# A change to a kernel

A Trainium2 kernel in raw Bass. Each change is traced through the code before it is run; then its result is given, and at the end why.

## The kernel

This version passes the check below. Parts that the changes do not touch are left out, as marked.

~~~python
from collections import namedtuple
from contextlib import ExitStack
import concourse.bass as bass
from concourse import mybir
F32 = mybir.dt.float32
F32R = mybir.dt.float32r
BF16 = mybir.dt.bfloat16
I32 = mybir.dt.int32
ALU = mybir.AluOpType
ACT = mybir.ActivationFunctionType
AX = mybir.AxisListType.X
P = 128
GROUP = 4
# ... lines 14 to 23 stand in the diff
    T = B * N
    NT = T // P
    NG = NT // GROUP
    KD = D // P
    HEADS = 16
    HD = D // HEADS
    HID = fc_w.shape[1]
    KM = HID // P
    E = b_switch.shape[0]
    CAP = int(CAP_FACTOR * T / E)
    SLOTS = E * CAP
    ST = CAP // P
    EH = w1.shape[2]
    KE = EH // P
    PAIRS = KE // 2
    GT = GROUP * P
    NOWHERE = 1 << 16
    SETS = P // 8
    BATCH = 4 * GROUP
    BATCHES = NT // BATCH
    assert KD == 2 and HEADS * HD == D and KE % 2 == 0 and ST == 2
    x_rows = x_in.rearrange("b n d -> (b n) d")
    out_rows = out.rearrange("b n d -> (b n) d")
    table = nc.dram_tensor("table", [SLOTS, 2], F32).ap()
# ... lines 48 to 50 left out
    with ExitStack() as ctx:
        def sem(name):
            return ctx.enter_context(nc.semaphore(name))
        def sems(name, n):
            return [sem(f"{name}{i}") for i in range(n)]
        def tile(stack, name, shape, dt=F32):
            return stack.enter_context(nc.sbuf_tensor(name, shape, dt))
        def tiles(stack, name, n, shape, dt=F32):
            return [tile(stack, f"{name}{i}", shape, dt) for i in range(n)]
        def f32(ap):
            return ap.bitcast(F32)
# ... lines 62 to 72 left out
        col_rows = E * KE + KM + 4 * KD
        cols = tile(ctx, "cols", [P, col_rows])
        C_FCB = E * KE
# ... lines 76 to 102 left out
        s_mean, s_centred = sem("switch_mean"), sem("switch_centred")
        s_ast, s_art = sem("a_stats"), sem("a_roots")
        s_aturn, s_axt = sem("a_turned"), sem("a_xt_made")
        s_alog, s_alge, s_alt = sem("a_logits"), sem("a_logits_out"), sem("a_logits_turned")
        s_apick, s_aseen, s_acount = sem("a_picked"), sem("a_seen"), sem("a_counted")
        s_aexp, s_adisp, s_amark = sem("a_exped"), sem("a_dispatched"), sem("a_marked")
        s_parts = sem("a_parts")
        s_aslot = sem("a_slotted")
        s_atab, s_apass, s_amade, s_astored = (
            sem("a_slots_made"), sem("a_pass_factors"), sem("a_passed"), sem("a_stored"))
        s_piece = sems("piece_loaded", 4)
        s_shift, s_shifted = sem("last_row_spread"), sem("qkv_rows_shifted")
        s_whigh = sem("middle_high_made")
        s_wlow = sem("middle_low_made")
        s_bstat, s_broot, s_bturn, s_bfeat = sem("b_stats"), sem("b_roots"), sem("b_turned"), sem("b_features")
        s_blog, s_blge, s_blt = sem("b_logits"), sem("b_logits_out"), sem("b_logits_turned")
        s_bpick, s_bexp, s_bseen, s_bcount = sem("b_picked"), sem("b_exped"), sem("b_seen"), sem("b_counted")
        s_bdisp, s_bident, s_bfac, s_bmade = sem("b_dispatched"), sem("b_numbered"), sem("b_factors"), sem("b_passed")
# ... lines 121 to 127 stand in the diff
        def weight_buffers(stack, name):
            raw = tile(stack, f"{name}_raw", [P, KD, EH])
            w2s = tiles(stack, f"{name}_w2", 2, [P, KE, D])
            w1s = [tiles(stack, f"{name}_w1{b}", 2, [P, KD, EH], F32R) for b in range(2)]
            return raw, w1s, w2s
# ... lines 133 to 138 stand in the diff
            else:
                table = None
                slot = tile(stack, f"{n}_slot", [P, E * ST, 1], I32)[:]
                scale = tile(stack, f"{n}_scale", [P, E * ST, 1])[:]
            buf = ExpertBufs(
                table=table, slot=slot, scale=scale,
                token=tile(stack, f"{n}_token", [P, E * ST], I32),
                rows=tiles(stack, f"{n}_rows", 3, [P, ST, D]),
                unit=tiles(stack, f"{n}_unit", 2, [P, ST, D]),
                stat=tiles(stack, f"{n}_stat", 2, [P, ST, 6]),
                mean_var=tiles(stack, f"{n}_mv", 2, [P, ST, 2]),
# ... lines 150 to 157 stand in the diff
            xa = experts(phase, "a", 0, None, x_rows, mid_rows)
            small_a = tile(phase, "ra_small", [P, 9, NT])
            mv_a = tile(phase, "ra_mv", [P, NT, 2])
            fold_q = tile(phase, "fold_q", [P, 3, KD, 3])
            bias_q = tile(phase, "bias_q", [3, D])
            bias_q_parts = tiles(phase, "bias_q_part", 2, [3, D], F32R)
            rstd_a = tile(phase, "ra_rstd", [P, NT])
            with ExitStack() as inner:
                piece_raw = tiles(inner, "piece_raw", 2, [P, KM * D])
            xt_a = [rows[:, s].rearrange("p (k t) -> p k t", k=KD) for rows in xa.buf.rows + xa.buf.unit[0:1]
                    for s in range(ST)]
            lgt_a = tiles(phase, "ra_lgt", 2, [P, P])
            stat_a = tile(phase, "ra_stat", [P, NT, 6])
            lg_a = tile(phase, "ra_lg", [P, NT, E])
            lgb_a = tile(phase, "ra_lgb", [P, NT, E])
            sub_a = tile(phase, "ra_sub", [P, NT, E])
            mask_a = tile(phase, "ra_mask", [P, NT, E])
            hot_a = tile(phase, "ra_hot", [P, NT, E], BF16)
# ... lines 176 to 181 left out
            mark_a = tiles(phase, "ra_mark", MARKS, [P, CAP], BF16)
# ... lines 183 to 188 left out
            place_i = tile(phase, "ra_place_i", [P, CAP], I32)
            place = tile(phase, "ra_place", [P, CAP], BF16)
# ... lines 191 to 234 left out
        with ExitStack() as phase:
            xb = experts(phase, "b", 1, table, late_rows, out_rows)
# ... lines 237 to 259 left out
        def group_at(s, first):
            g, t = divmod(s - first, GROUP)
# ... lines 262 to 267 left out
        def turned_at(s, half):
            found = []
            for n in range((NG - 1) * GROUP):
                g, i = divmod(n, GROUP)
# ... lines 272 to 275 left out
        def passed_at(s):
            g, half = divmod(s - 20, GROUP)
# ... lines 278 to 282 left out
        def issue_keys(engine, n, t):
            i, rows = n % 2, slice(n * P, (n + 1) * P)
            engine.dma_start(keys[i][t * HEADS:(t + 1) * HEADS, :, t * HD:(t + 1) * HD],
                             qkv_rows[1, rows, :].rearrange(
                                 "(s t) (h d) -> t h s d", t=8, h=HEADS)[t]).then_inc(s_kvin[i], 16)
        def issue_queries(engine, n, t):
            i, rows = n % 2, slice(n * P, (n + 1) * P)
            engine.dma_start(queries[i][t * HD:(t + 1) * HD, :, t * HEADS:(t + 1) * HEADS],
                             qkv_rows[0, rows, :].rearrange(
# ... lines 292 to 304 left out
        def ln_column(i, k):
            return cols[:, C_LN + i * KD + k:C_LN + i * KD + k + 1]
        FOLD = 4
        SHIFTED = 3 * KD
        last_row = small_a[:, 0:4].rearrange("p a t -> p (a t)")
        shift_of = [bank[6][:, 0:D], bank[6][:, D:2 * D], bank[7][:, 0:D]]
        def chunks_through(i):
            return sum(c[0] <= i for c in chunks)
        def piece_view(i):
            _, n, parts = pieces[i]
            return piece_raw[i % 2][:, 0:n * (parts[-1][1] + parts[-1][2])].rearrange("p (k n) -> p k n", k=n)
        def piece_cut(i, w, k, c, given):
            cut = w[:, k, c:c + D]
            if i == 0 and c == 0:
                return cut.rearrange("p (h d) -> p d h", h=HEADS) if given else cut.rearrange("p (d h) -> p d h", d=HD)
            return cut
        block = ctx.enter_context(nc.Block())
        @block.sync
        def _(sp):
# ... lines 324 to 334 stand in the diff
                sp.wait_ge(s_bmade, n + 2)
                sp.dma_start(out_rows[n * P:(n + 2) * P, :].rearrange("(t p) d -> p t d", p=P),
                             pass_b[:, n % GROUP:n % GROUP + 2]).then_inc(s_bstored[n // 2 % 2], 16)
            def store_in_place(n):
                g, first = n // GROUP, n % (2 * GROUP)
                sp.wait_ge(s_bplace[g % 2], n % GROUP + 2)
                sp.dma_start(out_rows[n * P:(n + 2) * P, :].rearrange("(t p) d -> p t d", p=P),
                             x2[:, first:first + 2]).then_inc(s_bstored[n // 2 % 2], 16)
            def load_x(g):
                sp.dma_start(x_all[:, g * GROUP:(g + 1) * GROUP],
                             x_rows[g * GT:(g + 1) * GT, :].rearrange("(t p) d -> p t d", p=P)).then_inc(
                    s_x[GROUP + g - 1], 16)
            def store_quad(g):
                sp.wait_ge(s_amade, (g + 1) * GROUP)
                sp.dma_start(mid_rows[g * GT:(g + 1) * GT, :].rearrange("(t p) d -> p t d", p=P),
                             x_all[:, g * GROUP:(g + 1) * GROUP]).then_inc(s_astored, 16)
            for n in range(GROUP):
                sp.dma_start(x_all[:, n:n + 1],
                             x_rows[n * P:(n + 1) * P, :].rearrange("(t p) d -> p t d", p=P)).then_inc(s_x[n], 16)
# ... lines 354 to 358 left out
            sp.dma_start(table.rearrange("(p c) r -> p c r", p=P), blank[:]).then_inc(s_blank, 16)
            col_parts = [(b1.rearrange("e (m p) -> (e m) p", p=P), E * KE),
# ... lines 361 to 381 left out
            def read_table(ex):
                sp.dma_start(ex.buf.table[:], ex.slots.rearrange("(c p) r -> p c r", p=P)).then_inc(ex.sem.table, 16)
# ... lines 384 to 391 left out
            for u in range(E * PAIRS):
                x, j = divmod(u, PAIRS)
# ... lines 394 to 413 left out
            def store_grids(n):
                i, rows = n % 2, slice(n * P, (n + 1) * P)
                sp.wait_ge(s_feat, n + 1)
                sp.wait_ge(s_val, n + 1)
                sp.dma_start(qkv_rows[:, rows, :].rearrange("c p d -> p c d"),
                             feats[i][:].rearrange("p (c d) -> p c d", c=3)).then_inc(s_grid[i], 16)
            def load_keys(n):
                i, rows = n % 2, slice(n * P, (n + 1) * P)
# ... lines 422 to 426 left out
                sp.dma_start(values[i][:, :, 0:HD], qkv_rows[2, rows, :].rearrange(
# ... lines 428 to 442 left out
            sp.wait_ge(xa.sem.down, E * PAIRS)
# ... lines 444 to 476 left out
            for u in range((E - 2) * PAIRS):
                x, j = divmod(u, PAIRS)
# ... lines 479 to 482 left out
        def _(pool):
# ... lines 484 to 498 left out
            pool.iota(place_i[:], pattern=[[1, CAP]], base=1, channel_multiplier=0).then_inc(s_pool_const, 1)
# ... lines 500 to 518 left out
            def send(n):
                g, i = divmod(n, GROUP)
# ... lines 521 to 523 left out
                pool.indirect_dma_start(
                    table, bass.IndirectOffsetOnAxis(ap=dest_b[g % 2][:, i:i + 1], axis=0),
                    entry_b[g % 2][:, i], None, bounds_check=SLOTS - 1, oob_is_err=False).then_inc(s_bsent[g % 2], 16)
            def load_rows(x, ex):
                buf, token = ex.buf.rows[x % 3], ex.buf.token
                if x >= ex.first + 3:
                    pool.wait_ge(ex.sem.fin, (x - 2) * ST)
                for s in range(ST):
                    c = (x - ex.first) * ST + s
                    if c == 0:
                        pool.wait_ge(ex.sem.token, ex.end // E)
                    pool.indirect_dma_start(
                        buf[:, s], None, ex.source,
                        bass.IndirectOffsetOnAxis(ap=token[:, c:c + 1], axis=0)).then_inc(ex.sem.rows[x % 3][s], 16)
            def root_rows(x, ex):
                mv, rs = ex.buf.mean_var[x % 2], ex.buf.rstd[x % 2]
                pool.wait_ge(ex.sem.stat, 2 * ST * (x + 1))
                if x >= ex.first + 2:
                    pool.wait_ge(ex.sem.unit, ST * (x - 1))
# ... lines 543 to 545 left out
            def send_rows(x, ex):
                if x == 0:
                    pool.wait_ge(s_astored, 16 * NG)
                for s in range(ST):
                    c = x * ST + s
                    pool.wait_ge(ex.sem.fin, c + 1)
                    pool.indirect_dma_start(
                        ex.target, bass.IndirectOffsetOnAxis(ap=ex.buf.slot[:, c - ex.first * ST], axis=0),
                        ex.buf.fin[c % 4][:], None, bounds_check=T - 1,
                        oob_is_err=False).then_inc(ex.sem.sent[c % 4], 16)
            def run_experts(ex, between=None):
# ... lines 557 to 560 left out
                for u in range(ex.first * PAIRS, ex.end * PAIRS + 2):
                    x, j = divmod(u, PAIRS)
                    if j == 0 and x + 1 < ex.end:
                        root_rows(x + 1, ex)
                    if u >= ex.first * PAIRS + 2:
                        px, pj = divmod(u - 2, PAIRS)
                        if pj == PAIRS - 1:
                            send_rows(px, ex)
                            if px + 3 < ex.end:
# ... lines 570 to 578 left out
            def pass_factors(b):
                these = slice(b * BATCH, (b + 1) * BATCH)
# ... lines 581 to 608 left out
            def root(st, stat, rs, n):
                pool.wait_ge(stat, 2 * (n + 1))
# ... lines 611 to 613 left out
            def low_hidden(g, m):
                u = g * KM + m
                pool.wait_ge(s_hid, 2 * (u + 1))
                if u >= 3:
                    pool.wait_ge(s_down, u - 2)
                pool.tensor_tensor(hids[1][u % 3][:], hid[u % 2][:], f32(hids[0][u % 3][:]),
                                   ALU.subtract).then_inc(s_hidl, 1)
            for i in range(4):
                pool.wait_ge(xa.sem.sent[i], 16 * (E * ST // 4))
            pool.wait_ge(xa.sem.down, E * PAIRS)
            pool.wait_ge(s_wlow, len(chunks))
            pool.wait_ge(s_folded, 2)
            for s in range(MID_STEPS):
                g_up, j_up = divmod(s - 10, GROUP)
                if 0 <= g_up < NG:
                    low_hidden(g_up, 2 * j_up)
# ... lines 630 to 647 left out
                if 0 <= g_up < NG:
                    low_hidden(g_up, 2 * j_up + 1)
# ... lines 650 to 668 left out
        def _(act):
            def features(n, src):
# ... lines 671 to 673 left out
                act.copy(feat[n % GROUP][:], src[:, 0:D].rearrange("p (k t) -> p k t", k=KD)).then_inc(s_bfeat, 1)
            def logits_out_b(g, src):
                act.wait_ge(s_blog, g + 1)
                if g >= 1:
                    act.wait_ge(s_blt, g)
                act.copy(lgt_b[:], src[:, 0:P]).then_inc(s_blge, 1)
            def soften(g):
                act.wait_ge(s_bpick, 7 * g + 4)
                if g >= 2:
                    act.wait_ge(s_bdisp, 9 * (g - 2) + 2)
                act.activation(ex_b[g % 2][:], sub_b[g % 2][:], ACT.Exp).then_inc(s_bexp, 1)
            def identify(g):
                if g >= 2:
                    act.wait_ge(s_bsent[g % 2], 64 * (g // 2))
                act.copy(entry_b[g % 2][:, :, 0].bitcast(I32), token_id[:, g * GROUP:(g + 1) * GROUP]).then_inc(s_bident, 1)
            def high_weights(x, ex, c):
                cut = (slice(None), slice(None), slice(c * 2 * P, (c + 1) * 2 * P))
                act.wait_ge(ex.sem.got1[c], 16 * (x + 1))
# ... lines 692 to 697 stand in the diff
                if x >= ex.first + 2:
                    act.wait_ge(ex.sem.up, (x - 1) * PAIRS)
                act.copy(ex.buf.xts[x % 2][0][:], src).then_inc(ex.sem.xt, 1)
            def relus(x, j, ex):
                u = x * PAIRS + j
                dst = bank[u % 2]
                for i in range(2):
                    m = (x - ex.first) * KE + 2 * j + i
                    bias = cols[:, m:m + 1]
                    if i == 0:
                        act.wait_ge(ex.sem.up, u + 1)
                    if i == 0 and u >= ex.first * PAIRS + 4:
# ... lines 710 to 715 stand in the diff
                    x, j = divmod(u, PAIRS)
                    if x < ex.end:
                        relus(x, j, ex)
                        if j == 2 and x + 1 < ex.end:
                            turn_rows(x + 1, ex)
                    if x + 1 < ex.end:
                        high_weights(x + 1, ex, j)
                    if x < ex.end and between:
                        between(u)
            def turned_rows(n):
                act.wait_ge(s_aturn, n + 1)
                if n >= 8:
                    act.wait_ge(s_alog, n // GROUP - 1)
                act.copy(xt_a[n % 8], bank[n % 3][:, 0:D].rearrange("p (k t) -> p k t", k=KD)).then_inc(s_axt, 1)
            def logits_out(g):
                act.wait_ge(s_alog, g + 1)
                if g >= 2:
                    act.wait_ge(s_alt, g - 1)
                act.copy(lgt_a[g % 2][:], bank[4][:, 0:P]).then_inc(s_alge, 1)
            def soften_a(b):
                these = slice(b * BATCH, (b + 1) * BATCH)
                act.wait_ge(s_apick, 7 * b + 4)
                act.activation(ex_a[:, these], sub_a[:, these], ACT.Exp).then_inc(s_aexp, 1)
            def pass_rows(g):
                for n in range(g * GROUP, (g + 1) * GROUP):
                    if n % BATCH == 0:
                        act.wait_ge(s_apass, 4 * (n // BATCH + 1))
                    act.activation(x_all[:, n], x_all[:, n], ACT.Identity, bias=small_a[:, 7, n:n + 1],
                                   scale=small_a[:, 8, n:n + 1]).then_inc(s_amade, 1)
# ... lines 745 to 757 left out
            act.copy(cols[:], bank[2][:, 0:col_rows]).then_inc(s_cols, 1)
# ... lines 759 to 762 left out
            def middle_weights(u):
                if LATE <= u < LATE + len(chunks):
# ... lines 765 to 770 left out
                    if i in LN_OF:
                        act.activation(high, given, ACT.Identity, scale=ln_column(LN_OF[i], k)).then_inc(s_whigh, 1)
                    else:
                        act.copy(high, given).then_inc(s_whigh, 1)
            run_experts(xa, middle_weights)
            def turn_zn(n):
# ... lines 777 to 779 left out
                act.copy(xnts[0][n % 2][:], bank[B_TURN][:, 0:D].rearrange("p (k t) -> p k t", k=KD)).then_inc(s_xnh, 1)
            def turn_h(n):
                g, t = divmod(n, GROUP)
# ... lines 783 to 785 left out
                act.copy(hnts[0][g % 2][:, :, t * P:(t + 1) * P],
                         bank[B_TURN][:, 0:D].rearrange("p (k t) -> p k t", k=KD)).then_inc(s_hnh, 1)
            def qkv(n):
# ... lines 789 to 792 left out
                act.activation(soft, bank[B_QK][:], ACT.Relu, scale=-1.0).then_inc(s_soft, 1)
                act.wait_ge(s_soft, 2 * n + 1)
                act.activation(soft, soft, ACT.Exp, scale=-1.0).then_inc(s_soft, 1)
                act.wait_ge(s_vv, n + 1)
                act.copy(feats[n % 2][:, 2 * D:3 * D], bank[B_V][:, 0:D]).then_inc(s_val, 1)
# ... lines 798 to 803 left out
            def copy_kvt(n):
# ... lines 805 to 807 left out
                act.copy(kvt[:], bank[B_ATT][:].rearrange("p (i c) -> p i c", i=4)).then_inc(s_kvt, 1)
# ... lines 809 to 824 left out
            for s in range(MID_STEPS):
# ... lines 826 to 829 left out
                g_up, j_up = divmod(s - 10, GROUP)
# ... lines 831 to 836 left out
                if at(s, 5) is not None:
# ... lines 838 to 841 left out
                    act.copy(ots[0][n % 2][:], bank[B_KV][:, 0:D]).then_inc(s_o, 1)
# ... lines 843 to 879 left out
            for n in range(PASSED_IN_STEPS, (NG - 1) * GROUP):
                g, i = divmod(n, GROUP)
# ... lines 882 to 884 left out
                act.activation(row, row, ACT.Identity, bias=fac_b[g % 2][:, 2, i:i + 1],
                               scale=fac_b[g % 2][:, 3, i:i + 1]).then_inc(s_bplace[g % 2], 1)
# ... lines 887 to 895 left out
        def _(dve):
# ... lines 897 to 907 left out
            def choose(g, src):
# ... lines 909 to 920 left out
                dve.tensor_tensor(sub_b[g % 2][:], lg_b[:], best[:, 0].unsqueeze(2).broadcast_to(wide), ALU.subtract).then_inc(s_bpick, 1)
# ... lines 922 to 943 left out
            def dispatch(g):
# ... lines 945 to 952 left out
                dve.tensor_scalar(sm[:, 1], sm[:, 0], float(CAP), float(NOWHERE), ALU.is_gt, ALU.mult).then_inc(s_bdisp, 1)
                dve.scalar_tensor_tensor(out=sm[:, 2], in0=best[:, 1], scalar=float(-CAP), in1=sm[:, 0],
# ... lines 955 to 961 left out
                dve.scalar_tensor_tensor(out=dest[:], in0=sm[:, 2], scalar=float(CAP * E - 1), in1=sm[:, 1],
# ... lines 963 to 974 left out
                dve.wait_ge(s_bfac, 4 * g + 2)
                dve.tensor_scalar(shift, wm, -1.0, None, ALU.mult).then_inc(s_bfac, 1)
            def passed_in_place(n):
                g, i = divmod(n, GROUP)
                dve.wait_ge(s_bfac, 4 * (g + 1))
                dve.wait_ge(s_bturn, n + 1)
                dve.wait_ge(s_x2s[g % 2], 16 * (g // 2 + 1))
                row = x2[:, n % (2 * GROUP)]
                dve.tensor_scalar(row, row, fac_b[g % 2][:, 3, i:i + 1], fac_b[g % 2][:, 2, i:i + 1], ALU.mult,
                                  ALU.add).then_inc(s_bplace[g % 2], 1)
            def passed(n):
                g, i = divmod(n, GROUP)
                if i == 0:
                    dve.wait_ge(s_bfac, 4 * (g + 1))
                if n >= GROUP:
                    dve.wait_ge(s_bstored[n // 2 % 2], 16 * (n // GROUP))
                dve.tensor_scalar(pass_b[:, n % GROUP], x2[:, n % (2 * GROUP)], fac_b[g % 2][:, 3, i:i + 1],
                                  fac_b[g % 2][:, 2, i:i + 1], ALU.mult, ALU.add).then_inc(s_bmade, 1)
# ... lines 993 to 1000 stand in the diff
                for s in range(ST):
                    dve.wait_ge(ex.sem.rows[x % 3][s], 16 * (x // 3 + 1))
                    dve.bn_stats(st[:, s], buf[:, s]).then_inc(ex.sem.stat, 1)
                    if s == 0 and meanwhile:
                        meanwhile(0, PAIRS // 2)
                for s in range(ST):
                    dve.wait_ge(ex.sem.stat, 2 * ST * x + s + 1)
                    dve.bn_aggr(mv[:, s], st[:, s]).then_inc(ex.sem.stat, 1)
                for s in range(ST):
                    if s == 0:
                        dve.wait_ge(ex.sem.root, 2 * (x + 1))
                    if s == 0 and x >= ex.first + 2:
                        dve.wait_ge(ex.sem.turned, x - 1)
                    dve.tensor_scalar(unit[:, s], buf[:, s], mv[:, s, 0:1], rs[:, s:s + 1], ALU.subtract,
                                      ALU.mult).then_inc(ex.sem.unit, 1)
                if meanwhile:
                    meanwhile(PAIRS // 2, PAIRS)
            def low_rows(x, ex):
                hi, lo = ex.buf.xts[x % 2]
                dve.wait_ge(ex.sem.xt, x + 1)
                dve.tensor_tensor(lo[:], bank[4][:].rearrange("p (k c) -> p k c", k=KD), f32(hi[:]),
                                  ALU.subtract).then_inc(ex.sem.xtl, 1)
            def finish(x, ex):
                dst, buf = bank[2 + x % 2], ex.buf.rows[x % 3]
                for s in range(ST):
                    c = x * ST + s
                    if s == 0:
                        dve.wait_ge(ex.sem.down, (x + 1) * PAIRS)
                    if c >= ex.first * ST + 4:
                        dve.wait_ge(ex.sem.sent[c % 4], 16 * (c // 4))
                    dve.scalar_tensor_tensor(out=ex.buf.fin[c % 4][:], in0=dst[:, s * D:(s + 1) * D],
                                             scalar=ex.buf.scale[:, c - ex.first * ST], in1=buf[:, s], op0=ALU.mult,
                                             op1=ALU.add).then_inc(ex.sem.fin, 1)
            def run_experts(ex, between=None, meanwhile=None):
                if ex.slots is None:
                    dve.wait_ge(s_atab, 3)
                else:
                    dve.wait_ge(ex.sem.table, 16)
                dve.tensor_scalar(ex.buf.token[:], ex.buf.slot[:, :, 0], T - 1, None, ALU.min).then_inc(ex.sem.token, 1)
                if ex.slots is None:
                    dve.tensor_reduce(scale_a, found[:, :, 2:PARTS], AX, ALU.add).then_inc(s_atab, 1)
                    middle_biases()
                    dve.wait_ge(s_atab, 4)
                norm_rows(ex.first, ex, meanwhile)
# ... lines 1045 to 1050 stand in the diff
                        if j == 2 and x + 1 < ex.end:
                            low_rows(x + 1, ex)
                    if u >= ex.first * PAIRS + 2:
                        px, pj = divmod(u - 2, PAIRS)
                        if pj == PAIRS - 1:
                            finish(px, ex)
                    if x + 1 < ex.end:
                        low_weights(x + 1, ex, j)
                    if x < ex.end and between:
                        between(u)
            dve.memset(ones_bf[:], 1.0).then_inc(s_dve_const, 1)
            dve.memset(f32(ones_two[:]), 0.0).then_inc(s_dve_const, 1)
            dve.memset(centred[:], 0.0).then_inc(s_centred, 1)
            dve.memset(mean_mat[:], 1.0 / D).then_inc(s_centred, 1)
            dve.memset(seen_a[:, 0], 0.0).then_inc(s_aseen, 1)
            wide = [P, BATCH, E]
            def stats_a(g):
                for n in range(g * GROUP, (g + 1) * GROUP):
                    if g == 0:
# ... lines 1070 to 1076 left out
            def choose_a(b):
                these, step = slice(b * BATCH, (b + 1) * BATCH), 7 * b
# ... lines 1079 to 1091 left out
                dve.tensor_tensor(sub_a[:, these], lgb_a[:, these], best.unsqueeze(2).broadcast_to(wide),
                                  ALU.subtract).then_inc(s_apick, 1)
# ... lines 1094 to 1107 left out
            def factors_a(b):
                these, step = slice(b * BATCH, (b + 1) * BATCH), 11 * b
# ... lines 1110 to 1122 left out
                dve.tensor_tensor(rest_a[:, these], fields_a[:, these, 1], parts_a[:, these, 2],
                                  ALU.subtract).then_inc(s_adisp, 1)
# ... lines 1125 to 1127 left out
                dve.tensor_tensor(parts_a[:, these, 4], rest_a[:, these], parts_a[:, these, 3],
                                  ALU.subtract).then_inc(s_adisp, 1)
# ... lines 1130 to 1135 left out
            def marks_a(b):
                these, step = slice(b * BATCH, (b + 1) * BATCH), 11 * b
# ... lines 1138 to 1149 left out
            def middle_biases():
# ... lines 1151 to 1156 left out
                dve.tensor_tensor(low[:], bias_raw[:], f32(high[:]), ALU.subtract).then_inc(s_bias_split, 1)
# ... lines 1158 to 1160 left out
                dve.tensor_tensor(low_q, by_dim, f32(high_q), ALU.subtract).then_inc(s_bias_split, 1)
                dve.tensor_copy(bias_q[:], bias_raw[0:3, :]).then_inc(s_bias_split, 1)
            for g in range(NG):
                stats_a(g)
                if g == 0:
                    dve.wait_ge(s_mean, 1)
                    dve.tensor_tensor(centred[:, :, 0:E], switch_w[:], bank[7][:, 0:E].unsqueeze(1).broadcast_to([P, KD, E]),
                                      ALU.subtract).then_inc(s_centred, 1)
# ... lines 1169 to 1176 left out
                    dve.tensor_tensor(parts_a[:, :, 1], fields_a[:, :, 0], parts_a[:, :, 0], ALU.subtract).then_inc(s_parts, 1)
# ... lines 1178 to 1184 left out
            slot_a, scale_a = xa.buf.slot[:, :, 0], xa.buf.scale[:, :, 0]
# ... lines 1186 to 1192 left out
            def middle_weights(u):
                if LATE <= u < LATE + len(chunks):
# ... lines 1195 to 1198 left out
                    if i in LN_OF:
                        dve.scalar_tensor_tensor(out=low, in0=piece_cut(i, view, k, c, True), scalar=ln_column(LN_OF[i], k),
                                                 in1=f32(high), op0=ALU.mult, op1=ALU.subtract).then_inc(s_wlow, 1)
                    else:
                        dve.tensor_tensor(low, piece_cut(i, view, k, c, True), f32(high), ALU.subtract).then_inc(s_wlow, 1)
                if 0 <= u - LATE + 1 < SHIFTED:
# ... lines 1205 to 1207 left out
                    dve.scalar_tensor_tensor(out=row, in0=row, scalar=ln_column(0, k), in1=shift_of[c // D],
                                             op0=ALU.mult, op1=ALU.subtract).then_inc(s_shifted, 1)
# ... lines 1210 to 1217 left out
                if u == FOLD + 2:
# ... lines 1219 to 1226 left out
                    dve.tensor_tensor(low[:], bias_q[:], f32(high[:]), ALU.subtract).then_inc(s_bias_split, 1)
# ... lines 1228 to 1230 left out
                    dve.tensor_tensor(low_q, by_dim, f32(high_q), ALU.subtract).then_inc(s_bias_split, 1)
# ... lines 1232 to 1235 left out
            def low_o(n):
                dve.wait_ge(s_o, n + 1)
                dve.tensor_tensor(ots[1][n % 2][:], bank[B_KV][:, 0:D], f32(ots[0][n % 2][:]), ALU.subtract).then_inc(s_ol, 1)
# ... lines 1239 to 1251 left out
            def low_zn(n):
                dve.wait_ge(s_xnh, n + 1)
                dve.tensor_tensor(xnts[1][n % 2][:], bank[B_TURN][:, 0:D].rearrange("p (k t) -> p k t", k=KD),
                                  f32(xnts[0][n % 2][:]), ALU.subtract).then_inc(s_xnl, 1)
            def low_h(n):
                g, t = divmod(n, GROUP)
                dve.wait_ge(s_hnh, n + 1)
                dve.tensor_tensor(hnts[1][g % 2][:, :, t * P:(t + 1) * P],
                                  bank[B_TURN][:, 0:D].rearrange("p (k t) -> p k t", k=KD),
                                  f32(hnts[0][g % 2][:, :, t * P:(t + 1) * P]), ALU.subtract).then_inc(s_hnl, 1)
            def aggregate(st, stat, n):
                dve.wait_ge(stat, 2 * n + 1)
                dve.bn_aggr(st[:, 6:8], st[:, 0:6]).then_inc(stat, 1)
# ... lines 1265 to 1279 left out
            dve.wait_ge(xa.sem.down, E * PAIRS)
            dve.memset(seen_sum[:, 0], 0.0).then_inc(s_bseen, 1)
            dve.memset(zn[:, D - 1:D], 1.0).then_inc(s_zn, 1)
            for s in range(MID_STEPS):
# ... lines 1284 to 1291 left out
                if n1 is not None:
                    st = stz[n1 % 3]
                    dve.wait_ge(s_rsz, 3 * (n1 + 1))
                    dve.tensor_scalar(z[n1 % 5][:], x1[n1 % 8][:], st[:, 6:7], st[:, 8:9], ALU.subtract,
# ... lines 1296 to 1298 left out
                if n1 is not None:
                    if n1 >= 1:
                        dve.wait_ge(s_znt, n1)
                    dve.tensor_scalar(zn[:, 0:D - 1], x1[n1 % 8][:, 0:D - 1], st[:, 6:7], st[:, 9:10], ALU.subtract,
# ... lines 1303 to 1343 left out
                if n5 is not None:
# ... lines 1345 to 1348 left out
                    dve.tensor_scalar(hn[:], xo[n5 % 3][:], st[:, 6:7], st[:, 8:9], ALU.subtract,
# ... lines 1350 to 1372 left out
        def _(pe):
            def mm(dst, left, right, start=False, stop=False):
                return pe.matmul(dst, left, right, start=start, stop=stop, skip_group_check=True)
            def product(dst, left, right, first, last):
                (lh, ll), (rh, rl) = left, right
                mm(dst, lh, rh, start=first)
                mm(dst, lh, rl)
                return mm(dst, ll, rh, stop=last)
            def add_bias(dst, rows, first):
                mm(dst, ones_two[:, 0:P], rows, start=first)
# ... lines 1383 to 1389 left out
            def logits(g, dst):
                pe.wait_ge(s_bfeat, (g + 1) * GROUP)
                for k in range(KD):
                    for i in range(GROUP):
                        last = mm(dst[32 * i:32 * i + 32, 0:P], centred[:, k], feat[i][:, k], k == 0, k == KD - 1)
# ... lines 1395 to 1398 left out
            def count(g, dst):
# ... lines 1400 to 1402 left out
                mm(dst, upto[:], hot[:], start=True)
                for j in range(GROUP - 1):
                    mm(dst[:, j + 1:], ones_bf[:], hot[:, j:j + 1].broadcast_to([P, GROUP - 1 - j, E]))
                pe.wait_ge(s_bseen, 2 * g + 1)
                mm(dst, ones_bf[:], seen_sum[:, g % 2:g % 2 + 1].broadcast_to([P, GROUP, E]), stop=True).then_inc(s_bcount, 1)
            def turn_rows(x, ex):
                dst, unit = bank[4], ex.buf.unit[x % 2]
                pe.wait_ge(ex.sem.unit, ST * (x + 1))
                if x > ex.first:
                    pe.wait_ge(ex.sem.xtl, x)
                for k in range(KD):
                    for s in range(ST):
                        last = turn(dst[:, k * CAP + s * P:k * CAP + (s + 1) * P], unit[:, s, k * P:(k + 1) * P])
                last.then_inc(ex.sem.turned, 1)
            def up(x, j, ex):
                u = x * PAIRS + j
                dst = bank[u % 2]
                hi, lo = ex.w1s[x % 2]
# ... lines 1421 to 1429 stand in the diff
                        last = product(dst[:, i * CAP:(i + 1) * CAP],
                                       (hi[:, k, m * P:(m + 1) * P], lo[:, k, m * P:(m + 1) * P]),
                                       (xh[:, k], xl[:, k]), k == 0, k == KD - 1)
                last.then_inc(ex.sem.up, 1)
            def down(x, j, ex):
                u = x * PAIRS + j
                dst = bank[2 + x % 2]
                h, w = ex.buf.h[u % 4], ex.w2s[x % 2]
                if j == 0:
                    if x >= ex.first + 2:
                        pe.wait_ge(ex.sem.fin, ST * (x - 1))
                    if x == 0:
                        pe.wait_ge(s_bias_rows, 32)
                        pe.wait_ge(s_pool_const, 12)
# ... lines 1444 to 1455 stand in the diff
                for u in range(ex.first * PAIRS, ex.end * PAIRS + 2):
                    x, j = divmod(u, PAIRS)
                    if x < ex.end:
                        up(x, j, ex)
                        if j == 2 and x + 1 < ex.end:
                            turn_rows(x + 1, ex)
                    if u >= ex.first * PAIRS + 2:
                        px, pj = divmod(u - 2, PAIRS)
                        down(px, pj, ex)
                    if between:
                        between(u)
            def turn_x(n):
                g = n // GROUP
                pe.wait_ge(*((s_x[n], 16) if g == 0 else (s_x[GROUP + g - 1], 16)))
                if n >= 3:
                    pe.wait_ge(s_axt, n - 2)
                for k in range(KD):
                    last = turn(bank[n % 3][:, k * P:(k + 1) * P], x_all[:, n, k * P:(k + 1) * P])
                last.then_inc(s_aturn, 1)
            def logits_a(g):
# ... lines 1476 to 1480 left out
                for k in range(KD):
                    for i in range(GROUP):
                        last = mm(bank[4][32 * i:32 * i + 32, 0:P], centred[:, k], xt_a[(g * GROUP + i) % 8][:, k],
# ... lines 1484 to 1488 left out
            def count_a(b):
# ... lines 1490 to 1494 left out
                mm(dst, upto[:], hot_a[:, b0:b0 + BATCH], start=True)
                for j in range(BATCH - 1):
                    mm(dst[:, j + 1:], ones_bf[:], hot_a[:, b0 + j:b0 + j + 1].broadcast_to([P, BATCH - 1 - j, E]))
                mm(dst, ones_bf[:], seen_a[:, b:b + 1].broadcast_to([P, BATCH, E]), stop=True).then_inc(s_acount, 1)
            def slot_tokens(b):
                sums = bank[7][:, 0:E * ST * PARTS].rearrange("p (e s f) -> p s e f", s=ST, f=PARTS)
                pe.wait_ge(s_adisp, 11 * b + 9)
                for n in range(b * BATCH, (b + 1) * BATCH):
                    pe.wait_ge(s_amark, n + 1)
                    for s in range(ST):
                        last = mm(sums[:, s], mark_a[n % MARKS][:, s * P:(s + 1) * P], left_a[:, n], n == 0 and s == 0,
# ... lines 1506 to 1508 left out
            for g in range(NG + 2):
# ... lines 1510 to 1512 left out
                if g == 0:
# ... lines 1514 to 1516 left out
                    for k in range(KD):
                        last = mm(bank[7][:, 0:E], mean_mat[:], switch_w[:, k], k == 0, k == KD - 1)
# ... lines 1519 to 1531 left out
            def fold_ln1(u):
                if u == FOLD:
# ... lines 1534 to 1537 left out
                    mm(bank[6][:, 0:2 * D], last_row, piece_view(0)[:, KD - 1, 0:2 * D], True, True)
                    mm(bank[7][:, 0:D], last_row, piece_view(0)[:, KD - 1, 2 * D:3 * D], True, True)
                    for i in range(3):
                        for k in range(KD):
                            last = mm(bank[5][0:3, 0:D], fold_q[:, i, k], piece_view(0)[:, k, i * D:(i + 1) * D],
# ... lines 1543 to 1546 left out
            for m in range(KM):
                for k in range(KD):
                    last = mm(bank[B_DOWN][:, m:m + 1], piece_view(2)[:, k, m * P:(m + 1) * P], ln_column(3, k),
                              m == k == 0, m == KM - 1 and k == KD - 1)
            last.then_inc(s_folded, 1)
            def sum_kv(n):
# ... lines 1553 to 1555 left out
                for i in range(4):
                    for j in range(4):
                        last = mm(bank[B_ATT][32 * j:32 * j + 32, i * P:(i + 1) * P], values[n % 2][:, set_of(i, j)],
# ... lines 1559 to 1565 left out
            def sum_att(n):
                pe.wait_ge(s_kv, n + 1)
                pe.wait_ge(s_qin[n % 2], 16 * 8 * (n // 2 + 1))
                for i in range(4):
                    for j in range(4):
                        last = mm(bank[B_ATT][32 * j:32 * j + 32, i * P:(i + 1) * P], kv[:, i, 32 * j:32 * j + 32],
# ... lines 1572 to 1578 left out
            def up_mid(g, m):
# ... lines 1580 to 1590 left out
                for k in range(KD):
                    last = product(bank[b][:], (up_w[0][:, k, m * P:(m + 1) * P], up_w[1][:, k, m * P:(m + 1) * P]),
                                   (hnts[0][g % 2][:, k], hnts[1][g % 2][:, k]), k == 0, k == KD - 1)
                last.then_inc(s_up, 1)
            def down_mid(g, m):
# ... lines 1596 to 1598 left out
                for t in range(GROUP):
# ... lines 1600 to 1604 left out
                    last = product(dst, (hids[0][u % 3][:, t * P:(t + 1) * P], hids[1][u % 3][:, t * P:(t + 1) * P]),
                                   (down_w[0][:, m], down_w[1][:, m]), False, m == KM - 1)
                last.then_inc(s_down, 1)
            def project(n):
# ... lines 1609 to 1611 left out
                for k in range(KD):
                    last = product(dst, (ots[0][n % 2][:, k * P:(k + 1) * P], ots[1][n % 2][:, k * P:(k + 1) * P]),
                                   (o_w[0][:, k], o_w[1][:, k]), False, k == KD - 1)
                last.then_inc(s_wo, 1)
            def qkv(n, v_free):
                hi, lo = xnts[0][n % 2], xnts[1][n % 2]
                pe.wait_ge(s_xnl, n + 1)
                for b, c0, w, done in ((B_QK, 0, 2 * D, s_qk), (B_V, 2 * D, D, s_vv)):
# ... lines 1620 to 1624 left out
                    for k in range(KD):
                        last = product(dst, (hi[:, k], lo[:, k]),
# ... lines 1627 to 1635 left out
            for s in range(MID_STEPS):
                g_up, j_up = divmod(s - 10, GROUP)
                g_down, j_down = divmod(s - 11, GROUP)
# ... lines 1639 to 1751 left out
~~~

## The check

Each version is built for the chip and then run in the instruction-level simulator with its race detector on. The run must end, and the outputs must be finite and agree with the reference within bounds. A version can fail by a data race, a semaphore race, a deadlock, NaN or inf, wrong values, a read of memory that it has not written, or a refusal by the build. The simulator fills memory that was never written with NaN and refuses most reads of bytes that still belong to an earlier tile.

## Change 1, to the kernel above

~~~diff
--- before.py
+++ after.py
@@ -14,10 +14,10 @@
 EPS = 1e-5
 ATTN_EPS = 1e-6
 CAP_FACTOR = 0.5
-ExpertBufs = namedtuple("ExpertBufs", "table slot token scale rows unit stat mean_var rstd xts h fin")
+ExpertBufs = namedtuple("ExpertBufs", "table slot token scale rows unit stat mean_var rstd xts h fin hs")
 ExpertSems = namedtuple("ExpertSems", "table token rows stat root unit turned xt xtl up relu down fin sent "
-                                      "got1 got2 high1 low1")
-Experts = namedtuple("Experts", "slots source target first end raw w1s w2s buf sem")
+                                      "got1 got2 high1 low1 hlow")
+Experts = namedtuple("Experts", "slots source target first end raw w1s w2s buf sem split w2p")
 def build(nc, x_in, ln1_w, ln1_b, wq, bq, wk, bk, wv, bv, wo, bo, ln2_w, ln2_b,
           fc_w, fc_b, proj_w, proj_b, w_switch, b_switch, w1, b1, w2, b2, out):
     B, N, D = x_in.shape
@@ -121,7 +121,7 @@
         s_bsent, s_bstored = sems("b_sent", 2), sems("b_stored", 2)
         s_bplace = sems("b_passed_in_place", 2)
         one = {f: sem(f"experts_{f}") for f in ("table", "token", "stat", "root", "unit", "turned", "xt", "xtl",
-                                                "up", "relu", "down", "fin", "high1", "low1")}
+                                                "up", "relu", "down", "fin", "high1", "low1", "hlow")}
         expert_sems = ExpertSems(
             rows=[sems(f"experts_rows{b}", ST) for b in range(3)], sent=sems("experts_sent", 4),
             got1=sems("experts_got1", PAIRS), got2=sems("experts_got2", PAIRS), **one)
@@ -133,6 +133,9 @@
         def experts(stack, name, second, slots, source, target):
             raw, w1s, w2s = weight_buffers(stack, name)
             n = f"x{name}"
+            split = SPLIT if second else 0
+            w2p = [tiles(stack, f"{name}_w2p{b}", 2, [P, 2 * SPLIT, D], F32R) for b in range(2)] if second else None
+            hs = [tiles(stack, f"{n}_hs{b}", SPLIT, [P, 2, CAP], F32R) for b in range(2)] if second else None
             if second:
                 table = tile(stack, f"{n}_table", [P, E * ST, 2])
                 slot, scale = table[:, :, 0:1].bitcast(I32), table[:, :, 1:2]
@@ -150,8 +153,15 @@
                 rstd=tiles(stack, f"{n}_rstd", 2, [P, ST]),
                 xts=[tiles(stack, f"{n}_xt{b}", 2, [P, KD, CAP], F32R) for b in range(2)],
                 h=tiles(stack, f"{n}_h", 4, [P, 2, CAP]),
-                fin=tiles(stack, f"{n}_fin", 4, [P, D]))
-            return Experts(slots, source, target, second * E, (second + 1) * E, raw, w1s, w2s, buf, expert_sems)
+                fin=tiles(stack, f"{n}_fin", 4, [P, D]), hs=hs)
+            return Experts(slots, source, target, second * E, (second + 1) * E, raw, w1s, w2s, buf, expert_sems, split, w2p)
+        SPLIT = 2
+        def parts_made(x, c, second):
+            return x * PAIRS + max(x - E, 0) * SPLIT + c + (min(c, SPLIT) if x >= E else 0) + 1 + second
+        def relus_made(u, whole):
+            x, j = divmod(u, PAIRS)
+            split = max(x - E, 0) * SPLIT + (min(j + whole, SPLIT) if x >= E else 0)
+            return 2 * (u + 1) + split
         with ExitStack() as phase:
             x_all = tile(phase, "x_all", [P, NT, D])
             tile(phase, "below_values", [P, 2, SETS, 32])
@@ -324,11 +334,13 @@
             def load_weights(x, ex, c):
                 a, b = c * 2 * P, (c + 1) * 2 * P
                 if x > ex.first:
-                    sp.wait_ge(ex.sem.low1, (x - 1) * PAIRS + c + 1)
+                    sp.wait_ge(ex.sem.low1, parts_made(x - 1, c, False))
                 sp.dma_start(ex.raw[:, :, a:b],
                              w1[x - ex.first, :, a:b].rearrange("(k p) n -> p k n", p=P)).then_inc(ex.sem.got1[c], 16)
                 if x >= ex.first + 2:
                     sp.wait_ge(ex.sem.down, (x - 2) * PAIRS + c + 1)
+                if x > ex.first and c < ex.split:
+                    sp.wait_ge(ex.sem.high1, parts_made(x - 1, c, True))
                 sp.dma_start(ex.w2s[x % 2][:, 2 * c:2 * c + 2],
                              w2[x - ex.first, a:b].rearrange("(k p) n -> p k n", p=P)).then_inc(ex.sem.got2[c], 16)
             def store_passed(n):
@@ -692,6 +704,11 @@
                 if x >= ex.first + 2:
                     act.wait_ge(ex.sem.up, (x - 2) * PAIRS + c + 1)
                 act.copy(ex.w1s[x % 2][0][cut], ex.raw[cut]).then_inc(ex.sem.high1, 1)
+                if c < ex.split:
+                    act.wait_ge(ex.sem.got2[c], 16 * (x + 1))
+                    if x >= ex.first + 2:
+                        act.wait_ge(ex.sem.down, (x - 2) * PAIRS + c + 1)
+                    act.copy(ex.w2p[0][x % 2][:, 2 * c:2 * c + 2], ex.w2s[x % 2][:, 2 * c:2 * c + 2]).then_inc(ex.sem.high1, 1)
             def turn_rows(x, ex):
                 src = bank[4][:].rearrange("p (k c) -> p k c", k=KD)
                 act.wait_ge(ex.sem.turned, x + 1)
@@ -710,6 +727,9 @@
                         act.wait_ge(ex.sem.down, u - 3)
                     act.activation(ex.buf.h[u % 4][:, i], dst[:, i * CAP:(i + 1) * CAP], ACT.Relu,
                                    bias=bias).then_inc(ex.sem.relu, 1)
+                if j < ex.split:
+                    act.wait_ge(ex.sem.relu, relus_made(u, False))
+                    act.copy(ex.buf.hs[0][j][:], ex.buf.h[u % 4][:]).then_inc(ex.sem.relu, 1)
             def run_experts(ex, between=None):
                 turn_rows(ex.first, ex)
                 for u in range(ex.first * PAIRS, ex.end * PAIRS + 2):
@@ -993,8 +1013,18 @@
             def low_weights(x, ex, c):
                 high, low = ex.w1s[x % 2]
                 cut = (slice(None), slice(None), slice(c * 2 * P, (c + 1) * 2 * P))
-                dve.wait_ge(ex.sem.high1, x * PAIRS + c + 1)
+                dve.wait_ge(ex.sem.high1, parts_made(x, c, False))
                 dve.tensor_tensor(low[cut], ex.raw[cut], f32(high[cut]), ALU.subtract).then_inc(ex.sem.low1, 1)
+                if c < ex.split:
+                    pair = slice(2 * c, 2 * c + 2)
+                    dve.wait_ge(ex.sem.high1, parts_made(x, c, True))
+                    dve.tensor_tensor(ex.w2p[1][x % 2][:, pair], ex.w2s[x % 2][:, pair], f32(ex.w2p[0][x % 2][:, pair]),
+                                      ALU.subtract).then_inc(ex.sem.low1, 1)
+            def low_hidden(u, ex):
+                j = u % PAIRS
+                dve.wait_ge(ex.sem.relu, relus_made(u, True))
+                dve.tensor_tensor(ex.buf.hs[1][j][:], ex.buf.h[u % 4][:], f32(ex.buf.hs[0][j][:]),
+                                  ALU.subtract).then_inc(ex.sem.hlow, 1)
             def norm_rows(x, ex, meanwhile=None):
                 buf, unit = ex.buf.rows[x % 3], ex.buf.unit[x % 2]
                 st, mv, rs = ex.buf.stat[x % 2], ex.buf.mean_var[x % 2], ex.buf.rstd[x % 2]
@@ -1045,6 +1075,8 @@
                 low_rows(ex.first, ex)
                 for u in range(ex.first * PAIRS, ex.end * PAIRS + 2):
                     x, j = divmod(u, PAIRS)
+                    if u > ex.first * PAIRS and (u - 1) // PAIRS < ex.end and (u - 1) % PAIRS < ex.split:
+                        low_hidden(u - 1, ex)
                     if x < ex.end:
                         if j == 0 and x + 1 < ex.end:
                             norm_rows(x + 1, ex)
@@ -1421,9 +1453,9 @@
                 xh, xl = ex.buf.xts[x % 2]
                 if j == 0:
                     pe.wait_ge(ex.sem.xtl, x + 1)
-                pe.wait_ge(ex.sem.low1, u + 1)
+                pe.wait_ge(ex.sem.low1, parts_made(x, j, False))
                 if u >= ex.first * PAIRS + 2:
-                    pe.wait_ge(ex.sem.relu, 2 * (u - 1))
+                    pe.wait_ge(ex.sem.relu, relus_made(u - 2, False))
                 for i in range(2):
                     m = 2 * j + i
                     for k in range(KD):
@@ -1444,12 +1476,21 @@
                         pe.wait_ge(s_dve_const, 6)
                     for s in range(ST):
                         add_bias(dst[:, s * D:(s + 1) * D], bias_rows[:, (2 + x - ex.first) * D:(3 + x - ex.first) * D], s == 0)
-                pe.wait_ge(ex.sem.relu, 2 * (u + 1))
-                pe.wait_ge(ex.sem.got2[j], 16 * (x + 1))
+                if j < ex.split:
+                    pe.wait_ge(ex.sem.low1, parts_made(x, j, True))
+                    pe.wait_ge(ex.sem.hlow, (x - ex.first) * ex.split + j + 1)
+                else:
+                    pe.wait_ge(ex.sem.relu, relus_made(u, True))
+                    pe.wait_ge(ex.sem.got2[j], 16 * (x + 1))
                 for i in range(2):
                     m = 2 * j + i
                     for s in range(ST):
-                        last = mm(dst[:, s * D:(s + 1) * D], h[:, i, s * P:(s + 1) * P], w[:, m], stop=m == KE - 1)
+                        out, rows = dst[:, s * D:(s + 1) * D], slice(s * P, (s + 1) * P)
+                        if j < ex.split:
+                            last = product(out, (ex.buf.hs[0][j][:, i, rows], ex.buf.hs[1][j][:, i, rows]),
+                                           (ex.w2p[0][x % 2][:, m], ex.w2p[1][x % 2][:, m]), False, m == KE - 1)
+                        else:
+                            last = mm(out, h[:, i, rows], w[:, m], stop=m == KE - 1)
                 last.then_inc(ex.sem.down, 1)
             def run_experts(ex, between=None):
                 turn_rows(ex.first, ex)
~~~

### Trace

1. Hunks in order.
 - Namedtuples gain `hs`, `hlow`, `split`, `w2p`. A semaphore `experts_hlow` is added.
 - `experts`: for the second set only, four `w2p` tiles [P,4,D] F32R and four `hs` tiles [P,2,CAP] F32R. `SPLIT`, `parts_made` and `relus_made` are defined.
 - SP: the `low1` threshold is rewritten and a `high1` wait goes before the `w2s` load when `c < split`.
 - ACT: a copy `w2s`→`w2p[0]` (`high1`), and a copy `h`→`hs[0]` (`relu`).
 - DVE: `w2p[1]` (`low1`), `hs[1]` (`hlow`), and a `low_hidden(u-1)` call at the head of step u.
 - PE: thresholds on `low1` and `relu`, and a three-matmul `product` for j < 2 in the second set.

2. Names. `experts` reads `SPLIT`, which is assigned after the def but before `xa = experts(...)`, so the closure is filled by then. The first set has split 0 and `hs` and `w2p` None; each use sits behind `c < ex.split` or `j < ex.split`. In `down`, `out` is a new local of that function and does not touch the kernel's `out`.

3. `high1`/`low1` counts. `EH` is not printed as a number. Take PAIRS = 4 (j == 2 and PAIRS // 2 are used, h has four slots). For x < E, `parts_made(x,c,False)` = 4x+c+1, the old value. At x = E the engine increments: w1 c0 → 4E+1, w2 c0 → 4E+2, w1 c1 → 4E+3, w2 c1 → 4E+4, c2 → 4E+5, c3 → 4E+6. The formula gives c=0: 4E+1 and 4E+2; c=1: 4E+1+1+1 = 4E+3 and 4E+4; c=2: 4E+2+2+1 = 4E+5; c=3: 4E+6. At x = E+1: 4E+4+2+1 = 4E+7, the next one. At the last expert, x = 2E-1, the offset is (E-1)·2, matching the E-1 finished experts. ACT and DVE follow the same order, so both counts agree.

4. `relu` counts. For u = 4E: two relus → 8E+2, copy → 8E+3. `relus_made(u,False)` = 2(4E+1)+0 = 8E+2, whole = 8E+3. For j=1: relus → 8E+5, formula 2(4E+2)+1 = 8E+5; whole 8E+6. For j=2: 8E+8 against 2(4E+3)+2. x = E+1, j=0: two relus after 8E+10 give 8E+12, formula 2(4E+5)+2. `up` uses `relus_made(u-2, False)`, which divides u-2 itself, so crossing an expert is right: the bank's two reads are finished, and the copy does not read the bank. First set: split 0, old values.

5. `hlow`. `low_hidden` runs for j = 0, 1 of each late expert; `down` waits `(x-E)*2+j+1`: 1, 2, then 3, 4. Nothing increments it in the first set. Match.

6. Does a same-engine read on ACT see fresh relus? `act.wait_ge(ex.sem.relu, relus_made(u, False))` precedes the copy, so both halves of `h[u%4]` have completed.

7. Reuse of `h[u%4]`. Relus at u wait `down >= u-3`, so down(u-4) is done. For a split j that down no longer reads h, but it waited `hlow`, which DVE raises after reading h, and DVE had waited for the ACT copy. All readers are covered.

8. Reuse of `hs`. `hs[0][j]` at expert x was read by down(x-1,j), index u-4 under PAIRS = 4. The same `down >= u-3` covers it, on ACT before the copy. `hs[1][j]`: DVE waits for that copy's increment, which follows ACT's wait. For a larger PAIRS the old reader is still earlier; closed.

9. Reuse of `w2p`. ACT at x ≥ E+2 waits `down >= (x-2)*PAIRS+c+1`, down(x-2,c), which read exactly that pair (m = 2c, 2c+1). DVE's write to `w2p[1]` follows the `high1` second increment. Covered.

10. `w2s` readers are now ACT and DVE. SP reloads after down(x-2,c), which for c < 2 waited `low1` second. That includes DVE's read and, through `high1`, ACT's. `w2s` under c ≥ 2 is still read by PE, after `got2`.

11. Can two loads share `got2[c]` under ACT's wait? ACT waits 16(x+1). The load for x+1 first waits `high1 >= parts_made(x,c,True)`, after ACT passed that wait. With partial DMA counts in mind this is the needed ordering. For c ≥ 2 no new wait on `got2` exists; its wait in `down` and the load's wait are as they were.

12. Does the SP `high1` wait close a cycle? Load(E+1,c) raw waits low1 first of (E,c). The second part at (E,c) needs only `got2[c] >= 16(E+1)`, issued in the same `load_weights(E, c)` call as `got1[c]`, with no wait between for x = E. For x ≥ E+2 its down wait is older than one already needed. No cycle.

13. Step order, middle trip u. PE: up(u), down(u-2), needing hlow(u-2), made by DVE at head of step u-1, which needs ACT relus(u-2) and copy. ACT relus(u-2) need up(u-2) and down(u-6). DVE at step u waits relus(u-1), which need up(u-1), down(u-5). PE reaches up(u-1) after down(u-4), whose hlow came at DVE step u-3. ACT step u may block in `high_weights(x+1,j)` on got2; SP needs down(x-1,j) = down(u-4), which PE does by step u-2. Everything points backward. Last trips: u = end·4, (u-1)%4 = 3, no call; down for the last pairs has j = 2, 3. No stall.

14. Operands. `hs` and `w2p` are F32R written by `act.copy` and by DVE subtract with `f32(...)` on the high part, as `w1s` are. Matmul output is 256 fp32 columns at `dst[:, s*D...]`, inside one bank; start stays False, stop only at m == KE-1. Both DVE inputs are SBUF tensors starting at partition 0, so no quadrant mismatch. Numerically, dropping low·low is the scheme already used in `up`.

15. Space. Under CAP = 256, D = 256: w2p 4·4096 = 16 KiB, hs 4·2048 = 8 KiB, only in phase b, where `x_all` and `piece_raw` are gone. The total cannot be formed from printed lines.

16. Aliasing. `w2p` and `hs` come after the weight tiles and move later phase-b tiles up by 24 KiB. Whether these overlie middle buffers still in use when ACT runs `high_weights(E, ...)` depends on unprinted allocations and waits. It stays a residual risk, not a finding.

17. Weighing: counts, reuse and progress all close. The riskiest new access is ACT's copy into `w2p[0]` from `w2s`; its `got2` wait, its `down` wait and SP's `high1` wait close it within the phase. The remaining doubt is the hidden phase-b placement and space. A pass is expected.

Verdict before the run: it passes the check (chance of passing: 75 in 100).

### Result

The version passed the check. It also gave the right result on a Trainium2 chip.

## Why change 1 passed

A near version failed with a semaphore race:

~~~text
SemaphoreRace: SP (I-1024) increments semaphore 203:experts_got20 from 144 to 160 and is not ordered after Activation (I-3859)'s wait for it >= 144, which can be met by SP (I-1011) (incremented it to 144) and also by this update: on hardware the wait may pass after either.
~~~

From that version to this one:

~~~diff
--- before.py
+++ after.py
@@ -340,4 +340,6 @@
                 if x >= ex.first + 2:
                     sp.wait_ge(ex.sem.down, (x - 2) * PAIRS + c + 1)
+                if x > ex.first and c < ex.split:
+                    sp.wait_ge(ex.sem.high1, parts_made(x - 1, c, True))
                 sp.dma_start(ex.w2s[x % 2][:, 2 * c:2 * c + 2],
                              w2[x - ex.first, a:b].rearrange("(k p) n -> p k n", p=P)).then_inc(ex.sem.got2[c], 16)
~~~

The riskiest place is ACT's added `act.wait_ge(ex.sem.got2[c], 16 * (x + 1))` ahead of the copy into `w2p[0]`. In the near version its run reported SP raising `experts_got20` from 144 to 160 unordered with an Activation wait for 144. Since 144 = 16·9, that is x = 8 with c = 0; the increment to 160 is x = 9's load. The pair is likely the `high_weights` wait and the `w2s` load.

In that version the x = 9 load was preceded only by `low1 >= parts_made(8, 0, False)`, among the printed waits. DVE reaches that count after ACT's first `high1` increment, which comes before ACT waits on `got2`. The `down` wait begins at `ex.first + 2`, so it does not apply.

The added `sp.wait_ge(ex.sem.high1, parts_made(x - 1, c, True))` needs ACT's second increment, raised by the copy that follows the `got2` wait. The increment to 160 is thus ordered after the wait for 144. The rule, that a wait must not be open to an increment ordered neither after it nor after the increments it counts, fits the message. The Trainium skill's DMA page gives the hardware side: with two DMAs sharing one semaphore in flight, early completions of the later one can fill the count.

The trace in hindsight. The forecast was right. Step 11 decided it: it named ACT's `got2` wait, the next load and the `high1` wait between them, which is exactly the near version's difference. The message's 144 fits 16(x+1) at x = 8, the first late expert if E is 8. PAIRS = 4 in step 3 was inferred, since `EH` is not printed as a number. Steps 15 and 16 left the space total and phase-b placement open because allocations were left out; the pass settles both for the build and the simulator's checks. The right result on a chip is one more observation. For c ≥ 2 the ordering of the next load against PE's `got2` wait, or against the increments that wait counts, is not traced here; step 11 only said they stayed as they were.

To carry over. When a change adds an earlier-engine wait on a DMA semaphore that successive loads share, check that the next load's issuer waits for something signalled after that new wait or after the increments it counts, including on the first reuse where an `x >= first + 2` guard does not yet apply.
